# A change to a kernel

A Trainium2 kernel in raw Bass. Each change is traced through the code before it is run; then its result is given, and at the end why.

## The reference

~~~python
import numpy as np
import jax
import jax.numpy as jnp
def _softmax(x, axis=-1):
    return jax.nn.softmax(x, axis=axis)
def _gelu(x):
    return jax.nn.gelu(x, approximate=True)
def _silu(x):
    return jax.nn.silu(x)
def _sigmoid(x):
    return jax.nn.sigmoid(x)
def _layernorm(x, axis=-1, eps=1e-05):
    m = jnp.mean(x, axis=axis, keepdims=True)
    v = jnp.var(x, axis=axis, keepdims=True)
    return (x - m) / jnp.sqrt(v + eps)
def _scatter_add(tgt, idx, src, axis=0):
    return tgt.at[idx].add(src)
def _segment_sum(src, seg, n):
    return jax.ops.segment_sum(src, seg, n)
kernel_name = 'mk_gnn_preln_d2_gnn_r64_27f813'
def setup_inputs(seed: int=0):
    np.random.seed(seed)
    _w = jnp.asarray
    def _rec_inputs():
        import jax
        import jax.numpy as jnp
        _gk = jax.random.key(seed)
        x = -0.0003929 + 0.9999 * jax.random.normal(jax.random.fold_in(_gk, 1), (256, 1024), jnp.float32)
        _s = jax.random.randint(jax.random.fold_in(_gk, 2), (4096,), 0, 256, jnp.int32)
        _d = jax.random.randint(jax.random.fold_in(_gk, 3), (4096,), 0, 256, jnp.int32)
        _loop = jnp.arange(256, dtype=jnp.int32)
        src = jnp.concatenate([_s, _d, _loop])
        dst = jnp.concatenate([_d, _s, _loop])
        _o = jnp.argsort(dst, stable=True)
        src = src[_o]
        dst = dst[_o]
        edge_weight = -0.000130211 + 0.031236 * jax.random.normal(jax.random.fold_in(_gk, 13), (8448,), jnp.float32)
        return (x, src, dst, edge_weight)
    x, src, dst, edge_weight = _rec_inputs()
    def _L0_gnn_setup():
        import jax, jax.numpy as jnp
        import numpy as np
        NH, NO = (64, 192)
        N = NH + NO
        E_HH, E_OO, E_HO = (128, 640, 256)
        E = E_HH + E_OO + E_HO
        D = 1024
        key = jax.random.key(seed)
        ks = jax.random.split(key, 12)
        w = lambda k, s: jax.random.normal(k, s, jnp.float32) * 0.02
        return {'n_f': jax.random.normal(ks[0], (N, D), jnp.float32), 'W_hh': w(ks[1], (2 * D, D)), 'b_hh': jnp.zeros((D,), jnp.float32), 'W_oo': w(ks[2], (2 * D, D)), 'b_oo': jnp.zeros((D,), jnp.float32), 'W_ho': w(ks[3], (2 * D, D)), 'b_ho': jnp.zeros((D,), jnp.float32), 'W_a': w(ks[4], (D, 1)), 'b_a': jnp.zeros((1,), jnp.float32), 'W_hn': w(ks[5], (2 * D, D)), 'b_hn': jnp.zeros((D,), jnp.float32), 'W_on': w(ks[6], (2 * D, D)), 'b_on': jnp.zeros((D,), jnp.float32), 'edge_src': jax.random.randint(ks[7], (E,), 0, N, jnp.int32), 'edge_dst': jax.random.randint(ks[8], (E,), 0, N, jnp.int32)}
    _L0_gnn_all = _L0_gnn_setup()
    _L0_gnn_in = {k: v for k, v in _L0_gnn_all.items() if k in ('W_hh', 'b_hh', 'W_oo', 'b_oo', 'W_ho', 'b_ho', 'W_a', 'b_a', 'W_hn', 'b_hn', 'W_on', 'b_on')}
    del _L0_gnn_all
    def _L1_gnn_setup():
        import jax, jax.numpy as jnp
        import numpy as np
        INDIM = 1024
        OUTDIM = 1024
        NNZ = 1024
        N = 50000
        key = jax.random.key(seed)
        k1, k2, k3, k4, k5 = jax.random.split(key, 5)
        x = jax.random.normal(k1, (N, INDIM), dtype=jnp.float32)
        stdv = np.sqrt(6.0 / (INDIM + OUTDIM))
        nnz_weight = jax.random.uniform(k2, (NNZ,), dtype=jnp.float32, minval=-stdv, maxval=stdv)
        bias = jax.random.normal(k3, (OUTDIM,), dtype=jnp.float32) * 0.02
        row = jax.random.randint(k4, (NNZ,), 0, OUTDIM, dtype=jnp.int64)
        col = jax.random.randint(k5, (NNZ,), 0, INDIM, dtype=jnp.int64)
        edge_index = jnp.stack([row, col])
        return {'x': x, 'nnz_weight': nnz_weight, 'bias': bias, 'edge_index': edge_index}
    _L1_gnn_all = _L1_gnn_setup()
    _L1_gnn_in = {k: v for k, v in _L1_gnn_all.items() if k in ('bias',)}
    del _L1_gnn_all
    return {'x': x, 'src': src, 'dst': dst, 'edge_weight': edge_weight, 'L0_gnn_W_hh': _L0_gnn_in['W_hh'], 'L0_gnn_b_hh': _L0_gnn_in['b_hh'], 'L0_gnn_W_oo': _L0_gnn_in['W_oo'], 'L0_gnn_b_oo': _L0_gnn_in['b_oo'], 'L0_gnn_W_ho': _L0_gnn_in['W_ho'], 'L0_gnn_b_ho': _L0_gnn_in['b_ho'], 'L0_gnn_W_a': _L0_gnn_in['W_a'], 'L0_gnn_b_a': _L0_gnn_in['b_a'], 'L0_gnn_W_hn': _L0_gnn_in['W_hn'], 'L0_gnn_b_hn': _L0_gnn_in['b_hn'], 'L0_gnn_W_on': _L0_gnn_in['W_on'], 'L0_gnn_b_on': _L0_gnn_in['b_on'], 'L1_gnn_bias': _L1_gnn_in['bias']}
def reference(x, src, dst, edge_weight, L0_gnn_W_hh, L0_gnn_b_hh, L0_gnn_W_oo, L0_gnn_b_oo, L0_gnn_W_ho, L0_gnn_b_ho, L0_gnn_W_a, L0_gnn_b_a, L0_gnn_W_hn, L0_gnn_b_hn, L0_gnn_W_on, L0_gnn_b_on, L1_gnn_bias):
    import jax
    import jax.numpy as jnp
    def _L0_gnn_ref(n_f, W_hh, b_hh, W_oo, b_oo, W_ho, b_ho, W_a, b_a, W_hn, b_hn, W_on, b_on, edge_src, edge_dst):
        import jax, jax.numpy as jnp
        import numpy as np
        NH, NO = (64, 192)
        N = NH + NO
        E_HH, E_OO, E_HO = (128, 640, 256)
        E = E_HH + E_OO + E_HO
        D = 1024
        feat = jnp.concatenate([n_f[edge_src], n_f[edge_dst]], axis=1)
        e_hh = jax.nn.relu(feat[:E_HH] @ W_hh + b_hh)
        e_oo = jax.nn.relu(feat[E_HH:E_HH + E_OO] @ W_oo + b_oo)
        e_ho = jax.nn.relu(feat[E_HH + E_OO:] @ W_ho + b_ho)
        e_f = jnp.concatenate([e_hh, e_oo, e_ho], axis=0)
        logit = (e_f @ W_a + b_a)[:, 0]
        m = jax.lax.stop_gradient(jax.ops.segment_max(logit, edge_dst, num_segments=N))
        ex = jnp.exp(logit - m[edge_dst])
        den = jax.ops.segment_sum(ex, edge_dst, num_segments=N)
        alpha = ex / den[edge_dst]
        z_f = jax.ops.segment_sum(alpha[:, None] * n_f[edge_src], edge_dst, num_segments=N)
        nf2 = jnp.concatenate([n_f, z_f], axis=1)
        h_new = jax.nn.relu(nf2[:NH] @ W_hn + b_hn)
        o_new = jax.nn.relu(nf2[NH:] @ W_on + b_on)
        return jnp.concatenate([h_new, o_new], axis=0)
    def _L1_gnn_ref(x, nnz_weight, bias, edge_index):
        import jax, jax.numpy as jnp
        import numpy as np
        INDIM = 1024
        OUTDIM = 1024
        NNZ = 1024
        N = 50000
        row, col = (edge_index[0], edge_index[1])
        W = jnp.zeros((OUTDIM, INDIM), dtype=nnz_weight.dtype).at[row, col].add(nnz_weight)
        return x @ W.T + bias
    edge_index = jnp.stack([src, dst])
    h = jnp.maximum(_layernorm(x, axis=-1), 0.0)
    x = x + _L0_gnn_ref(h, L0_gnn_W_hh, L0_gnn_b_hh, L0_gnn_W_oo, L0_gnn_b_oo, L0_gnn_W_ho, L0_gnn_b_ho, L0_gnn_W_a, L0_gnn_b_a, L0_gnn_W_hn, L0_gnn_b_hn, L0_gnn_W_on, L0_gnn_b_on, src, dst)
    h = jnp.maximum(_layernorm(x, axis=-1), 0.0)
    x = x + _L1_gnn_ref(h, edge_weight, L1_gnn_bias, edge_index)
    return x
_drawn_inputs = setup_inputs
def setup_inputs(seed=0):
    import zlib
    import numpy as np
    out = dict(_drawn_inputs(seed))
    spreads = {'L0_gnn_b_hh': (0.0, 2.0),
     'L0_gnn_b_oo': (0.0, 2.0),
     'L0_gnn_b_ho': (0.0, 0.8),
     'L0_gnn_b_hn': (0.0, 0.1),
     'L0_gnn_b_on': (0.0, 0.1)}
    factors = {'L0_gnn_W_hh': 21.838,
     'L0_gnn_W_oo': 8.0,
     'L0_gnn_W_ho': 8.0,
     'L0_gnn_W_a': 8.0,
     'L1_gnn_bias': 2.968}
    for name, (base, spread) in spreads.items():
        noise = np.random.default_rng([zlib.crc32(name.encode()), seed]).standard_normal(out[name].shape)
        drawn = base * np.exp(spread * noise) if base else spread * noise
        out[name] = jnp.asarray(drawn.astype(out[name].dtype))
    for name, factor in factors.items():
        out[name] = (out[name] * factor).astype(out[name].dtype)
    return out
~~~

## The kernel

This version passes the check below. Parts that the changes do not touch are left out, as marked.

~~~python
import concourse.bass as bass
from concourse import mybir
from contextlib import ExitStack
P = 128
N = 256
NT = N // P
D = 1024
KC = D // P
HALF = 512
E = 8448
ET = E // P
NH = 64
OO_TILES = 5
# ... lines 14 to 16 left out
LOT = 3
# ... lines 18 to 24 left out
LOTS = lots()
NLOTS = len(LOTS)
EARLY = list(range(1 + OO_TILES))
# ... lines 28 to 48 left out
NEG = -3.0e38
# ... lines 50 to 54 left out
def gnn_block(nc, x, edge_ids, edge_w, weights, bias_rows, w_a, b_a, l1_bias, out):
# ... lines 56 to 60 left out
    p_ho = nc.dram_tensor("p_ho", (N, D), f32, kind="Internal").ap()
    q_ho = nc.dram_tensor("q_ho", (N, D), f32, kind="Internal").ap()
    p_oo = nc.dram_tensor("p_oo", (N, D), f32, kind="Internal").ap()
    q_oo = nc.dram_tensor("q_oo", (N, D), f32, kind="Internal").ap()
    by_tile = lambda t: t.rearrange("(a p) d -> p a d", p=P)
    ctx = ExitStack()
    with ctx:
        sb = lambda name, shape, dt: ctx.enter_context(nc.sbuf_tensor(name, shape, dt))
        pb = lambda name, shape, dt: ctx.enter_context(nc.psum_tensor(name, shape, dt))
        sem = lambda name: ctx.enter_context(nc.semaphore(name))
        def shared(*makes):
            with ExitStack() as part:
                return [part.enter_context(nc.sbuf_tensor(*m)) for m in makes]
# ... lines 74 to 77 left out
        T = sb("T", [P, 4, NT, D], f32)
        brep, inv, off, Z, Ex = shared(("brep", [P, D], f32), ("inv", [P, NT, N], f32), ("off", [P, NT, N], f32),
# ... lines 80 to 87 left out
        xs, h = shared(("xs", [P, NT, D], f32), ("h", [P, NT, D], f32))
# ... lines 89 to 91 left out
        biases = sb("biases", [LOW0 + 32, D], f32r)
        selr = sb("selr", [LOW0 + 32, BIASES], f32r)
        ids = sb("ids", [P, ET, 2], i32)
        idf = sb("idf", [P, ET, 2], f32)
        ewh = sb("ewh", [P, ET], f32r)
        ewl = sb("ewl", [P, ET], f32r)
        sel = sb("sel", [LOW0 + 32, BIASES], f32)
        ident = sb("ident", [P, P], f32)
        iota = sb("iota", [P, N], f32)
        zero = sb("zero", [P, HALF], bf16)
        bar = sb("bar", [P, 1], f32)
        st = sb("st", [P, NT, 2, 6], f32)
        mv = sb("mv", [P, NT, 2], f32)
        sd = sb("sd", [P, NT], f32)
# ... lines 106 to 111 stand in the diff
        lgl = sb("lgl", [P, 2, LOT], f32r)
        brow, ew = shared(("brow", [LOW0 + 32, D], f32), ("ew", [P, ET], f32))
        few = sb("few", [P, 2, NT, N], f32)
        L_few = sb("L_few", [P, 2, NT, N], f32)
        mx = sb("mx", [P, 2, NT], f32)
        nm = sb("nm", [P, 2, NT], f32)
        ed = sb("ed", [P, NT], f32)
        fall = sb("fall", [P, NT], f32)
        ohd = sb("ohd", [P, RING, N], f32r)
        ohs = sb("ohs", [P, RING, N], f32r)
        A = sb("A", [P, NT, N], f32)
        den = sb("den", [P, NT], f32)
        psG = pb("psG", [P, 4, HALF], f32)
        psB = pb("psB", [P, 2, HALF], f32)
        psA = pb("psA", [P, NT, N], f32)
        psW = pb("psW", [P, NT, N], f32)
        psC = psB[:, 0, :].rearrange("p (c n) -> p c n", n=N)
# ... lines 129 to 131 left out
        s_x = [sem(f"x_in{t}") for t in range(NT)]
        s_ids, s_ew, s_wa, s_small = map(sem, ("ids_in", "ew_in", "wa_in", "small_in"))
        s_w = [sem(f"w_in{i}") for i in range(WSLOTS)]
        s_hi, s_lo, s_wused = sem("w_high_made"), sem("w_low_made"), sem("w_used")
        s_lb, s_const, s_eps, s_pool = sem("l1_bias_in"), sem("const_made"), sem("eps_made"), sem("pool_step")
        s_idf = sem("ids_as_float")
        s_hst, s_hg = sem("h_stored"), [sem("hsrc_in"), sem("hdst_in")]
        s_tab = [sem("p_ho_stored"), sem("q_ho_stored"), sem("p_oo_stored"), sem("q_oo_stored")]
        s_gp = [sem(f"p_rows{i}") for i in range(NP)]
        s_gq = [sem(f"q_rows{i}") for i in range(NQ)]
        s_sum, s_used = sem("rows_added"), sem("rows_used")
        s_v = sem("vector_step")
        s_h, s_hT, s_hTc, s_hTl, s_hTf = sem("h_made"), sem("hT_made"), sem("hT_high"), sem("hT_low"), sem("hT_copied")
        s_hsT, s_hsTc = sem("hsT_made"), sem("hsT_copied")
        s_evac = sem("unit_copied")
        s_ewh, s_bh, s_bl = sem("weights_high"), sem("biases_high"), sem("biases_low")
        s_hh, s_split = sem("hh_logit"), sem("logits_split")
        s_ohs, s_ohd = sem("src_onehot"), sem("dst_onehot")
        s_wprod, s_lprod = sem("weight_products"), sem("logit_products")
        s_counted, s_placed = sem("edges_counted"), sem("logits_placed")
        s_few, s_Lfew = sem("few_counts_copied"), sem("few_logits_copied")
        s_ef, s_exf = sem("few_exp_in"), sem("few_exp_out")
        s_ed, s_ex, s_fall = sem("exp_in"), sem("exp_out"), sem("max_fall_out")
        s_alpha = sem("A_over_den")
        s_xlo, s_ylo = sem("x_again"), sem("tail_columns_ready")
        s_AT, s_ATc, s_up = sem("AT_made"), sem("AT_copied"), sem("update_made")
# ... lines 158 to 163 stand in the diff
        def _(sp):
            for t in range(NT):
                sp.dma_start(xs[:, t, :], by_tile(x)[:, t, :]).then_inc(s_x[t], 16)
# ... lines 167 to 176 left out
            for q in range(WSLOTS, CHUNKS):
                if q - WSLOTS < SPLIT:
                    sp.wait_ge(s_lo, q - WSLOTS + 1)
                else:
                    sp.wait_ge(s_wused, uses_before(q))
                load(q)
                if q == 2 * WSLOTS:
                    sp.dma_start(wa[:, :], w_a.broadcast_to((P, D))).then_inc(s_wa, 16)
            sp.wait_ge(s_wused, uses_before(CHUNKS))
            sp.dma_start(brep[:, :], l1_bias.broadcast_to((P, D))).then_inc(s_lb, 16)
            sp.wait_ge(s_tab[2], 16)
            sp.dma_start(x1[:, :, :], by_tile(x)).then_inc(s_xlo, 16)
            for n, t in enumerate(TAIL):
                sp.wait_ge(s_ylo, n + 1)
                sp.dma_start(by_tile(out)[:, t, N:D], x1[:, t, N:D]).then_inc(s_out, 16)
            for n, t in enumerate(TAIL):
                sp.wait_ge(s_o, n + 1)
                sp.dma_start(by_tile(out)[:, t, 0:N], x1[:, t, 0:N]).then_inc(s_out, 16)
            sp.wait_ge(s_out, 16 * 2 * NT)
# ... lines 196 to 201 stand in the diff
            nc.gpsimd.memset(zero[:, :], 0.0)
            nc.gpsimd.iota(iota[:, :], pattern=[[1, N]], base=0, channel_multiplier=0,
# ... lines 204 to 218 left out
                                             ).then_inc(s_hg[c], 16)
            def p_rows(i):
# ... lines 221 to 227 stand in the diff
                t = GATHERED[i]
                if t == 1:
                    pool.wait_ge(s_tab[2], 16)
                nc.gpsimd.indirect_dma_start(out=Gp[:, i % NP, :], out_offset=None, in_=p_oo if t <= OO_TILES else p_ho,
                                             in_offset=bass.IndirectOffsetOnAxis(ap=ids[:, t, 0:1], axis=0)
                                             ).then_inc(s_gp[i % NP], 16)
            def q_rows(i):
# ... lines 235 to 241 stand in the diff
                nc.gpsimd.indirect_dma_start(out=Gq[:, i % NQ, :], out_offset=None, in_=q_oo if t <= OO_TILES else q_ho,
                                             in_offset=bass.IndirectOffsetOnAxis(ap=ids[:, t, 1:2], axis=0)
# ... lines 244 to 250 left out
                p_rows(i)
        @block.scalar
# ... lines 253 to 262 stand in the diff
            act.dma_start(by_tile(h_rows), h[:, :, :]).then_inc(s_hst, 16)
            def high(q):
                act.wait_ge(s_w[q % WSLOTS], 16 * (q // WSLOTS + 1))
                if q >= WSLOTS:
                    act.wait_ge(s_wused, q - WSLOTS + 1)
                nc.scalar.copy(Wh[:, q % WSLOTS, :], W[:, q % WSLOTS, :]).then_inc(s_hi, 1)
# ... lines 269 to 274 stand in the diff
                    nc.scalar.copy(T[:, table, b // 2, b % 2 * HALF:(b % 2 + 1) * HALF], psG[:, b, :]
                                   ).then_inc(s_evac, 1)
            def store(copied, table, dram, stored):
                act.wait_ge(s_evac, copied)
                act.dma_start(by_tile(dram), T[:, table, :, :]).then_inc(stored, 16)
            for b in range(4):
                highs(b, b + 1)
                act.wait_ge(s_hT, b + 1)
                nc.scalar.copy(hTh[:, 2 * b:2 * b + 2, :], hT_banks[b].rearrange("p (k n) -> p k n", n=N)
                               ).then_inc(s_hTc, 1)
            highs(4, 6)
            for b in range(4):
                act.wait_ge(s_hTl, b + 1)
                nc.scalar.copy(hT[:, 2 * b:2 * b + 2, :], hT_banks[b].rearrange("p (k n) -> p k n", n=N)
                               ).then_inc(s_hTf, 1)
            act.wait_ge(s_ew, 16)
            nc.scalar.copy(ewh[:, :], ew[:, :]).then_inc(s_ewh, 1)
            act.wait_ge(s_small, 48)
            nc.scalar.copy(biases[:, :], brow[:, :]).then_inc(s_bh, 1)
# ... lines 294 to 309 stand in the diff
                    act.wait_ge(s_ohs, first + i + 1)
                    if w >= WRING:
                        act.wait_ge(s_counted, w - WRING + 1)
                    for half, val in enumerate((ewh, ewl)):
                        last = nc.scalar.activation(RW[:, w % WRING, half, :], ohs[:, (first + i) % RING, :].bitcast(f32),
                                                    ACT.Copy, scale=val[:, t:t + 1].bitcast(f32))
                    last.then_inc(s_wprod, 1)
            def logit_products(g):
                act.wait_ge(s_split, g + 1)
                for i, t in enumerate(LOTS[g]):
# ... lines 320 to 322 left out
                    for half, val in enumerate((lgh, lgl)):
                        last = nc.scalar.activation(RL[:, n % LRING, half, :],
# ... lines 325 to 330 stand in the diff
            weight_products(0, EARLY)
            for kind, seen in enumerate((1, len(EARLY))):
                act.wait_ge(s_counted, seen)
                nc.scalar.copy(few[:, kind, :, :], psC).then_inc(s_few, 1)
# ... lines 335 to 342 stand in the diff
                    nc.scalar.copy(L_few[:, g // LAST_OO, :, :], psF).then_inc(s_Lfew, 1)
                done += JOBS_IN[g]
                if g - LAST_OO == 2:
                    act.wait_ge(s_ef, 1)
                    for c in range(NT):
                        nc.scalar.activation(L_few[:, :, c, :], L_few[:, :, c, :], ACT.Exp, bias=nm[:, 0, c:c + 1]
                                             ).then_inc(s_exf, 1)
# ... lines 350 to 359 stand in the diff
                nc.scalar.activation(Ex[:, c, :], Z[:, c, :], ACT.Exp, bias=nm[:, 1, c:c + 1]).then_inc(s_ex, 1)
            act.wait_ge(s_ed, 2)
            nc.scalar.activation(fall[:, :], ed[:, :], ACT.Exp).then_inc(s_fall, 1)
            nc.scalar.activation(warm[:, :], epst[:, :], ACT.Sqrt)
            act.wait_ge(s_counted, ET)
            nc.scalar.copy(Wd[:, :, :], psW[:, :, :]).then_inc(s_Wd, 1)
            for j in range(NT):
                act.wait_ge(s_AT, j + 1)
                nc.scalar.copy(AT[:, j, :], psB[:, j, 0:N]).then_inc(s_ATc, 1)
            for n, t in enumerate(TAIL):
                act.wait_ge(s_st2, n + 1)
                nc.scalar.activation(sd[:, t:t + 1], mv[:, t, 1:2], ACT.Sqrt, bias=epst[:, 0:1]).then_inc(s_sd2, 1)
                act.wait_ge(s_nb2, n + 1)
                nc.scalar.activation(h2[:, t, :], x1[:, t, 0:N], ACT.Relu, bias=nb[:, t:t + 1],
                                     scale=rs[:, t:t + 1]).then_inc(s_h2, 1)
                act.wait_ge(s_h2T, n + 1)
                nc.scalar.copy(h2T[:, :, t * P:(t + 1) * P], psB[:, t, 0:N].rearrange("p (j n) -> p j n", n=P)
                               ).then_inc(s_h2Tc, 1)
        @block.vector
        def _(dve):
            steps = [0]
            def mark(ins):
                steps[0] += 1
                ins.then_inc(s_v, 1)
# ... lines 384 to 400 stand in the diff
                                        ALU.subtract).then_inc(s_lo, 1)
            for b in range(4):
                low(b)
                dve.wait_ge(s_hTc, b + 1)
                nc.vector.tensor_tensor(hTl[:, 2 * b:2 * b + 2, :], hT_banks[b].rearrange("p (k n) -> p k n", n=N),
                                        hTh[:, 2 * b:2 * b + 2, :].bitcast(f32), ALU.subtract).then_inc(s_hTl, 1)
            for q in range(4, KC):
                low(q)
            dve.wait_ge(s_bh, 2)
# ... lines 410 to 416 stand in the diff
            dve.wait_ge(s_wa, 16)
            dve.wait_ge(s_small, 48)
            dve.wait_ge(s_const, 1)
            dve.wait_ge(s_idf, 1)
            def onehot(n, tile):
                if RING <= n < RING + len(EARLY):
                    dve.wait_ge(s_counted, n + 1 - RING)
                elif n >= RING:
                    dve.wait_ge(s_placed, n + 1 - RING - len(EARLY))
# ... lines 426 to 429 left out
            def total(i):
                dve.wait_ge(s_gp[i % NP], 16 * (i // NP + 1))
                dve.wait_ge(s_gq[i % NQ], 16 * (i // NQ + 1))
                nc.vector.tensor_tensor(Gp[:, i % NP, :], Gp[:, i % NP, :], Gq[:, i % NQ, :], ALU.add).then_inc(s_sum, 1)
            def logit(i, col):
                dve.wait_ge(s_sum, i + 1)
                nc.vector.scalar_tensor_tensor(out=Gp[:, i % NP, :], in0=Gp[:, i % NP, :], scalar=0.0, in1=wa[:, :],
                                               op0=ALU.max, op1=ALU.mult, accum_out=col).then_inc(s_used, 1)
            def hh_logit(col):
                dve.wait_ge(s_wused, SPLIT + HH)
                both = psG[:, 0:2, :].rearrange("p b d -> p (b d)")
                nc.vector.scalar_tensor_tensor(out=both, in0=both, scalar=0.0, in1=wa[:, :], op0=ALU.max, op1=ALU.mult,
                                               accum_out=col).then_inc(s_hh, 1)
            def lot_onehots(g, k0, k1):
                if g < NLOTS:
                    for k in range(k0, min(k1, len(LOTS[g]))):
                        onehot(ENTRY[g] + k, LOTS[g][k])
            def lot_start(g):
                if g < NLOTS and LOTS[g][0]:
                    total(PLACE[LOTS[g][0]])
            def lot_logits(g):
# ... lines 451 to 457 stand in the diff
                    else:
                        hh_logit(col)
            def lot_split(g):
                size = len(LOTS[g])
                if LOTS[g][0]:
                    dve.wait_ge(s_used, PLACE[LOTS[g][-1]] + 1)
                else:
                    dve.wait_ge(s_hh, 1)
                if g >= 2:
                    dve.wait_ge(s_lprod, LTH[LOTS[g - 2][-1]] + 1)
                chain(nc.vector.tensor_scalar(lgh[:, g % 2, 0:size], lg[:, g % 2, 0:size], bar[:, 0:1], None, ALU.add))
                nc.vector.scalar_tensor_tensor(out=lgl[:, g % 2, 0:size], in0=lg[:, g % 2, 0:size], scalar=bar[:, 0:1],
                                               in1=lgh[:, g % 2, 0:size].bitcast(f32), op0=ALU.add, op1=ALU.subtract
                                               ).then_inc(s_split, 1)
            def few_max():
                dve.wait_ge(s_tab[3], 16)
                dve.wait_ge(s_few, 2)
                chain(nc.vector.tensor_scalar(inv_few[:, :, :, :], few[:, :, :, :], 1.0, None, ALU.max))
                chain(nc.vector.reciprocal(inv_few[:, :, :, :], inv_few[:, :, :, :]))
                dve.wait_ge(s_Lfew, 2)
                chain(nc.vector.tensor_tensor(L_few[:, :, :, :], L_few[:, :, :, :], inv_few[:, :, :, :], ALU.mult))
                chain(nc.vector.tensor_scalar(inv_few[:, :, :, :], few[:, :, :, :], 0.5, NEG, ALU.is_lt, ALU.mult))
                chain(nc.vector.tensor_tensor(L_few[:, :, :, :], L_few[:, :, :, :], inv_few[:, :, :, :], ALU.add))
                for c in range(NT):
                    last = mark(nc.vector.tensor_reduce(mx[:, 0, c:c + 1], L_few[:, :, c, :], AX.XY, ALU.max))
                dve.wait_ge(s_v, last)
                nc.vector.tensor_scalar(nm[:, 0, :], mx[:, 0, :], -1.0, None, ALU.mult).then_inc(s_ef, 1)
            def few_sums():
                dve.wait_ge(s_exf, NT)
                chain(nc.vector.tensor_tensor(L_few[:, :, :, :], L_few[:, :, :, :], few[:, :, :, :], ALU.mult))
                chain(nc.vector.tensor_tensor(A[:, :, :], L_few[:, 0, :, :], L_few[:, 1, :, :], ALU.add))
# ... lines 489 to 494 stand in the diff
                lot_start(g + 1)
                lot_split(g)
                if g - LAST_OO == 2:
# ... lines 498 to 515 stand in the diff
            nc.vector.tensor_tensor(ed[:, :], mx[:, 0, :], mx[:, 1, :], ALU.subtract).then_inc(s_ed, 1)
            for c in range(NT):
                dve.wait_ge(s_ex, c + 1)
                scaled = mark(nc.vector.tensor_tensor(Ex[:, c, :], Ex[:, c, :], psC[:, c, :], ALU.mult))
            dve.wait_ge(s_fall, 1)
            for c in range(NT):
                dve.wait_ge(s_v, scaled - NT + 1 + c)
                summed = mark(nc.vector.scalar_tensor_tensor(out=A[:, c, :], in0=A[:, c, :], scalar=fall[:, c:c + 1],
                                                             in1=Ex[:, c, :], op0=ALU.mult, op1=ALU.add,
                                                             accum_out=den[:, c:c + 1]))
            dve.wait_ge(s_v, summed)
            chain(nc.vector.tensor_scalar(den[:, :], den[:, :], 0.5, None, ALU.max))
            chain(nc.vector.reciprocal(den[:, :], den[:, :]))
            for c in range(NT):
                nc.vector.tensor_scalar(A[:, c, :], A[:, c, :], den[:, c:c + 1], None, ALU.mult).then_inc(s_alpha, 1)
            dve.wait_ge(s_lb, 16)
            dve.wait_ge(s_xlo, 16)
            for n, t in enumerate(TAIL):
                for half in range(2):
                    cols = slice(half * HALF, (half + 1) * HALF)
                    dve.wait_ge(s_up, 2 * n + half + 1)
                    chain(nc.vector.scalar_tensor_tensor(out=x1[:, t, cols], in0=psG[:, 2 * t + half, :], scalar=0.0,
                                                         in1=x1[:, t, cols], op0=ALU.max, op1=ALU.add))
                    chain(nc.vector.bn_stats(st[:, t, half, :], x1[:, t, cols]))
                nc.vector.bn_aggr(mv[:, t, :], st[:, t, :, :].rearrange("p b s -> p (b s)")).then_inc(s_st2, 1)
                dve.wait_ge(s_sd2, n + 1)
                chain(nc.vector.reciprocal(rs[:, t:t + 1], sd[:, t:t + 1]))
                nc.vector.scalar_tensor_tensor(out=nb[:, t:t + 1], in0=mv[:, t, 0:1], scalar=-1.0,
                                               in1=rs[:, t:t + 1], op0=ALU.mult, op1=ALU.mult).then_inc(s_nb2, 1)
            for n, t in enumerate(TAIL):
                nc.vector.tensor_tensor(x1[:, t, N:D], x1[:, t, N:D], brep[:, N:D], ALU.add).then_inc(s_ylo, 1)
                dve.wait_ge(s_h2, n + 1)
                chain(nc.vector.tensor_tensor(x1[:, t, 0:N], x1[:, t, 0:N], brep[:, 0:N], ALU.add))
            for n, t in enumerate(TAIL):
                dve.wait_ge(s_y, n + 1)
                nc.vector.tensor_tensor(x1[:, t, 0:N], x1[:, t, 0:N], (psW, psA)[t][:, 0, :], ALU.add).then_inc(s_o, 1)
# ... lines 552 to 561 stand in the diff
                                                   h[:, t, k * P:(k + 1) * P], ident[:, :])
                    if t == NT - 1:
# ... lines 564 to 589 stand in the diff
                                     skip_group_check=True)
            everyone = slice(0, P)
# ... lines 592 to 598 stand in the diff
                    clear(whole(psA))
            pe.wait_ge(s_bl, 1)
            pe.wait_ge(s_bh, 2)
# ... lines 602 to 608 stand in the diff
                        pe.wait_ge(s_hg[r // 2], 16)
                    if r >= 2:
                        pe.wait_ge(s_hsTc, r - 1)
# ... lines 612 to 618 left out
            def place(maps, bank, slot):
                for c in range(NT):
                    for m in maps:
                        ins = nc.tensor.matmul(bank[:, c, :], ohd[:, slot, c * P:(c + 1) * P], m,
                                               start=False, stop=False, skip_group_check=True)
                return ins
            def count(first, tiles):
                for i, t in enumerate(tiles):
                    slot, w = (first + i) % RING, NTH[t]
                    pe.wait_ge(s_ohs, first + i + 1)
                    pe.wait_ge(s_ohd, first + i + 1)
                    if t == 1:
                        pe.wait_ge(s_few, 1)
                    elif t == HO[0]:
                        pe.wait_ge(s_few, 2)
                    if t <= 1 or t == HO[0]:
                        clear(psB[:, 0, :])
                    place([ohs[:, slot, :]], psC, slot)
                    pe.wait_ge(s_wprod, w + 1)
                    place([RW[:, w % WRING, half, :] for half in range(2)], psW, slot).then_inc(s_counted, 1)
            def lot_count(g):
                if g < NLOTS and LOTS[g][0] > OO_TILES:
                    count(ENTRY[g], LOTS[g])
            def lot_place(g):
                for i, t in enumerate(LOTS[g]):
                    n = LTH[t]
                    if t == 0:
                        clear(psB[:, 1, :])
                    elif t == 1:
                        pe.wait_ge(s_Lfew, 1)
                        clear(psB[:, 1, :])
                    bank = psF if t <= OO_TILES else psA
                    pe.wait_ge(s_lprod, n + 1)
# ... lines 652 to 658 stand in the diff
                    chunk_in(q)
                    for half in range(2):
                        last = nc.tensor.matmul(psG[:, half, :], hsT[:, c, k, :],
# ... lines 662 to 669 stand in the diff
                    q = SPLIT + HH + j
                    s = q % WSLOTS
# ... lines 672 to 685 stand in the diff
                    last.then_inc(s_wused, 1)
                    return
                q = SPLIT + HH + PLAIN + 2 * k
# ... lines 689 to 696 stand in the diff
                                     start=False, stop=False, skip_group_check=True)
                chunk_in(q + 1)
                for half in range(2):
                    cols = slice(half * HALF, (half + 1) * HALF)
                    nc.tensor.matmul(psG[0:NH, half, :], hT[:, k, 0:NH], W[:, hn, cols],
                                     start=False, stop=False, skip_group_check=True)
# ... lines 703 to 715 stand in the diff
                    pe.wait_ge(s_alpha, c + 1)
# ... lines 717 to 723 stand in the diff
                        for rows, v in parts:
                            last = nc.tensor.matmul(psG[rows, 2 * t + half, :],
                                                    AT[:, j, t * P + rows.start:t * P + rows.stop],
                                                    T[:, v, j, half * HALF:(half + 1) * HALF],
# ... lines 728 to 766 left out
~~~

## The check

Each version is built for the chip and then run in the instruction-level simulator with its race detector on. The run must end, and the outputs must be finite and agree with the reference within bounds. A version can fail by a data race, a semaphore race, a deadlock, NaN or inf, wrong values, a read of memory that it has not written, or a refusal by the build. The simulator fills memory that was never written with NaN and refuses most reads of bytes that still belong to an earlier tile.

## Change 1, to the kernel above

~~~diff
--- before.py
+++ after.py
@@ -106,6 +106,8 @@
         rs = sb("rs", [P, NT], f32)
         nb = sb("nb", [P, NT], f32)
         epst = sb("epst", [P, 1], f32)
+        minus = sb("minus", [P, 1], f32)
+        large = sb("large", [P, 1], f32)
         warm = sb("warm", [P, 1], f32)
         lg = sb("lg", [P, 2, LOT], f32)
         lgh = sb("lgh", [P, 2, LOT], f32r)
@@ -158,6 +160,8 @@
         s_Wd, s_st2, s_sd2, s_nb2, s_h2 = sem("Wd_copied"), sem("var2"), sem("std2"), sem("norm2"), sem("h2_made")
         s_h2T, s_h2Tc, s_y, s_o, s_out = sem("h2T_made"), sem("h2T_copied"), sem("y_made"), sem("out_ready"), sem("out_stored")
         s_var, s_sd, s_nb = sem("var1"), sem("std1"), sem("norm1")
+        s_half, s_evd = sem("first_rows_ready"), sem("odd_banks_copied")
+        s_cm = sem("counts_guarded")
         ALL_JOBS = SPLIT + HH + JOBS
         block = ctx.enter_context(nc.Block())
         @block.sync
@@ -196,6 +200,8 @@
         @block.gpsimd
         def _(pool):
             nc.gpsimd.memset(epst[:, :], EPS).then_inc(s_eps, 1)
+            nc.gpsimd.memset(minus[:, :], -1.0)
+            nc.gpsimd.memset(large[:, :], -NEG)
             nc.gpsimd.memset(ident[:, :], 0.0).then_inc(s_pool, 1)
             nc.gpsimd.memset(sel[:, :], 0.0).then_inc(s_pool, 1)
             nc.gpsimd.memset(brow[:, :], 0.0).then_inc(s_pool, 1)
@@ -221,7 +227,7 @@
                 if i >= NP:
                     pool.wait_ge(s_used, i - NP + 1)
                 elif i == 0:
-                    pool.wait_ge(s_tab[0], 16)
+                    pool.wait_ge(s_tab[0], 32)
                     pool.wait_ge(s_hT, 4)
                 elif i == NP - 2:
                     pool.wait_ge(s_hsT, 4)
@@ -235,7 +241,7 @@
                 if i >= NQ:
                     pool.wait_ge(s_sum, i - NQ + 1)
                 elif i == 0:
-                    pool.wait_ge(s_tab[1], 16)
+                    pool.wait_ge(s_tab[1], 32)
                 t = GATHERED[i]
                 if t == 1:
                     pool.wait_ge(s_tab[3], 16)
@@ -253,10 +259,10 @@
         def _(act):
             act.wait_ge(s_eps, 1)
             nc.scalar.activation(warm[:, :], epst[:, :], ACT.Sqrt)
-            act.wait_ge(s_var, NT)
-            nc.scalar.activation(sd[:, :], mv[:, :, 1], ACT.Sqrt, bias=epst[:, 0:1]).then_inc(s_sd, 1)
             for t in range(NT):
-                act.wait_ge(s_nb, 1)
+                act.wait_ge(s_var, t + 1)
+                nc.scalar.activation(sd[:, t:t + 1], mv[:, t, 1:2], ACT.Sqrt, bias=epst[:, 0:1]).then_inc(s_sd, 1)
+                act.wait_ge(s_nb, t + 1)
                 nc.scalar.activation(h[:, t, :], xs[:, t, :], ACT.Relu, bias=nb[:, t:t + 1],
                                      scale=rs[:, t:t + 1]).then_inc(s_h, 1)
             act.wait_ge(s_h, NT)
@@ -269,6 +275,16 @@
             def highs(q0, q1):
                 for q in range(q0, q1):
                     high(q)
+            def evac_even(unit):
+                for t in range(NT):
+                    if t == 0:
+                        act.wait_ge(s_half, unit + 1)
+                    else:
+                        act.wait_ge(s_wused, (unit + 1) * KC)
+                    nc.scalar.copy(T[:, unit, t, 0:HALF], psG[:, 2 * t, :]).then_inc(s_evac, 1)
+                    act.wait_ge(s_evac, 2 * unit + t + 1)
+                    act.wait_ge(s_evd, 2 * unit + t + 1)
+                    act.dma_start(by_tile((p_ho, q_ho)[unit])[:, t, :], T[:, unit, t, :]).then_inc(s_tab[unit], 16)
             def evac(jobs, table):
                 act.wait_ge(s_wused, jobs)
                 for b in range(2 * NT):
@@ -294,16 +310,14 @@
             act.wait_ge(s_const, 1)
             nc.scalar.copy(selr[:, :], sel[:, :]).then_inc(s_bh, 1)
             highs(6, KC + 3)
-            evac(KC, 0)
-            store(4, 0, p_ho, s_tab[0])
+            evac_even(0)
             highs(KC + 3, KC + 4)
             for r in range(4):
                 highs(KC + 4 + r, KC + 5 + r)
                 act.wait_ge(s_hsT, r + 1)
                 nc.scalar.copy(hsT[:, r // 2, 4 * (r % 2):4 * (r % 2) + 4, :],
                                psB[:, r % 2, :].rearrange("p (k e) -> p k e", e=P)).then_inc(s_hsTc, 1)
-            evac(2 * KC, 1)
-            store(8, 1, q_ho, s_tab[1])
+            evac_even(1)
             def weight_products(first, tiles):
                 for i, t in enumerate(tiles):
                     w = NTH[t]
@@ -325,6 +339,11 @@
                                                     ohs[:, (ENTRY[g] + i) % RING, :].bitcast(f32), ACT.Copy,
                                                     scale=val[:, g % 2, i:i + 1].bitcast(f32))
                     last.then_inc(s_lprod, 1)
+            def guard_counts():
+                act.wait_ge(s_counted, ET)
+                act.wait_ge(s_wused, ALL_JOBS)
+                nc.scalar.activation(inv[:, :, :], psC, ACT.Relu, bias=minus[:, 0:1]).then_inc(s_cm, 1)
+                nc.scalar.activation(off[:, :, :], psC, ACT.Relu, bias=large[:, 0:1], scale=NEG).then_inc(s_cm, 1)
             def lot_weights(g):
                 if LOTS[g][0] > OO_TILES:
                     weight_products(ENTRY[g], LOTS[g])
@@ -335,8 +354,12 @@
             lot_weights(0)
             done = 0
             for g in range(NLOTS):
-                if g + 1 < NLOTS:
+                if g + 1 < NLOTS - 1:
                     lot_weights(g + 1)
+                if g == NLOTS - 3:
+                    lot_weights(g + 2)
+                elif g == NLOTS - 2:
+                    guard_counts()
                 logit_products(g)
                 if g == HH_LOT or g == LAST_OO:
                     act.wait_ge(s_placed, LTH[LOTS[g][-1]] + 1)
@@ -350,10 +373,10 @@
                 if JOBS_IN[g] and done % KC == 0 and done < JOBS:
                     u = done // KC - 1
                     if u < 2:
-                        act.wait_ge(s_tab[u], 16)
+                        act.wait_ge(s_tab[u], 32)
                     evac(SPLIT + HH + done, u)
                     if u < 2:
-                        store(12 + 4 * u, u, (p_oo, q_oo)[u], s_tab[2 + u])
+                        store(8 + 4 * u, u, (p_oo, q_oo)[u], s_tab[2 + u])
             act.wait_ge(s_tab[3], 16)
             act.wait_ge(s_ed, 1)
             for c in range(NT):
@@ -384,17 +407,25 @@
                 return steps[0]
             def chain(ins):
                 dve.wait_ge(s_v, mark(ins))
-            def norm(rows, t, var_sem):
-                for b in range(2):
-                    chain(nc.vector.bn_stats(st[:, t, b, :], rows[:, t, b * HALF:(b + 1) * HALF]))
-                nc.vector.bn_aggr(mv[:, t, :], st[:, t, :, :].rearrange("p b s -> p (b s)")).then_inc(var_sem, 1)
-            for t in range(NT):
-                dve.wait_ge(s_x[t], 16)
-                norm(xs, t, s_var)
-            dve.wait_ge(s_sd, 1)
-            chain(nc.vector.reciprocal(rs[:, :], sd[:, :]))
-            nc.vector.scalar_tensor_tensor(out=nb[:, :], in0=mv[:, :, 0], scalar=-1.0, in1=rs[:, :],
-                                           op0=ALU.mult, op1=ALU.mult).then_inc(s_nb, 1)
+            def half_stats(t, b):
+                chain(nc.vector.bn_stats(st[:, t, b, :], xs[:, t, b * HALF:(b + 1) * HALF]))
+            def variance(t):
+                nc.vector.bn_aggr(mv[:, t, :], st[:, t, :, :].rearrange("p b s -> p (b s)")).then_inc(s_var, 1)
+            def norm(t):
+                dve.wait_ge(s_sd, t + 1)
+                chain(nc.vector.reciprocal(rs[:, t:t + 1], sd[:, t:t + 1]))
+                nc.vector.scalar_tensor_tensor(out=nb[:, t:t + 1], in0=mv[:, t, 0:1], scalar=-1.0, in1=rs[:, t:t + 1],
+                                               op0=ALU.mult, op1=ALU.mult).then_inc(s_nb, 1)
+            dve.wait_ge(s_x[0], 16)
+            half_stats(0, 0)
+            half_stats(0, 1)
+            variance(0)
+            dve.wait_ge(s_x[1], 16)
+            half_stats(1, 0)
+            norm(0)
+            half_stats(1, 1)
+            variance(1)
+            norm(1)
             def low(q):
                 dve.wait_ge(s_hi, q + 1)
                 nc.vector.tensor_tensor(Wl[:, q % WSLOTS, :], W[:, q % WSLOTS, :], Wh[:, q % WSLOTS, :].bitcast(f32),
@@ -410,7 +441,16 @@
             low_rows = slice(LOW0, LOW0 + 32)
             nc.vector.tensor_tensor(biases[low_rows, :], brow[low_rows, :], biases[low_rows, :].bitcast(f32),
                                     ALU.subtract).then_inc(s_bl, 1)
+            def evac_odd(unit):
+                for t in range(NT):
+                    if t == 0:
+                        dve.wait_ge(s_half, unit + 1)
+                    else:
+                        dve.wait_ge(s_wused, (unit + 1) * KC)
+                    nc.vector.tensor_copy(T[:, unit, t, HALF:D], psG[:, 2 * t + 1, :]).then_inc(s_evd, 1)
             for k in range(KC):
+                if k == 3:
+                    evac_odd(0)
                 low(KC + k)
             dve.wait_ge(s_ewh, 1)
             chain(nc.vector.tensor_tensor(ewl[:, :], ew[:, :], ewh[:, :].bitcast(f32), ALU.subtract))
@@ -451,7 +491,10 @@
                 for k, t in enumerate(LOTS[g]):
                     if t and k:
                         total(PLACE[t])
-                    lot_onehots(g + 1, k, k + 1 if k + 1 < len(LOTS[g]) else LOT)
+                    if g < NLOTS - 2:
+                        lot_onehots(g + 1, k, k + 1 if k + 1 < len(LOTS[g]) else LOT)
+                    if g == NLOTS - 3 and k + 1 == len(LOTS[g]):
+                        lot_onehots(g + 2, 0, LOT)
                     col = lg[:, g % 2, k:k + 1]
                     if t:
                         logit(PLACE[t], col)
@@ -489,6 +532,7 @@
             for n, t in enumerate(EARLY):
                 onehot(n, t)
             lot_onehots(0, 0, LOT)
+            evac_odd(1)
             lot_start(0)
             for g in range(NLOTS):
                 lot_logits(g)
@@ -498,18 +542,16 @@
                     few_max()
                 elif g - LAST_OO == 3:
                     few_sums()
-            dve.wait_ge(s_wused, ALL_JOBS)
-            dve.wait_ge(s_counted, ET)
-            chain(nc.vector.tensor_scalar(inv[:, :, :], psC, 1.0, None, ALU.max))
+            dve.wait_ge(s_cm, 2)
+            chain(nc.vector.tensor_scalar(inv[:, :, :], inv[:, :, :], 1.0, None, ALU.add))
             chain(nc.vector.reciprocal(inv[:, :, :], inv[:, :, :]))
-            chain(nc.vector.tensor_scalar(off[:, :, :], psC, 0.5, NEG, ALU.is_lt, ALU.mult))
             dve.wait_ge(s_placed, ET)
             for c in range(NT):
                 scaled = mark(nc.vector.tensor_tensor(Z[:, c, :], psA[:, c, :], inv[:, c, :], ALU.mult))
             for c in range(NT):
                 dve.wait_ge(s_v, scaled - NT + 1 + c)
                 largest = mark(nc.vector.tensor_tensor_reduce(out=Z[:, c, :], in0=Z[:, c, :], in1=off[:, c, :], scale=1.0,
-                                                              scalar=mx[:, 0, c:c + 1], op0=ALU.add, op1=ALU.max,
+                                                              scalar=mx[:, 0, c:c + 1], op0=ALU.subtract, op1=ALU.max,
                                                               accum_out=mx[:, 1, c:c + 1]))
             dve.wait_ge(s_v, largest)
             nc.vector.tensor_scalar(nm[:, 1, :], mx[:, 1, :], -1.0, None, ALU.mult).then_inc(s_ed, 1)
@@ -552,10 +594,9 @@
         @block.tensor
         def _(pe):
             pe.wait_ge(s_const, 1)
-            for b in range(4):
-                for t in range(NT):
-                    if b == 0:
-                        pe.wait_ge(s_h, t + 1)
+            for t in range(NT):
+                pe.wait_ge(s_h, t + 1)
+                for b in range(4):
                     for i in range(2):
                         k = 2 * b + i
                         last = nc.tensor.transpose(hT_banks[b][:, (2 * i + t) * P:(2 * i + t + 1) * P],
@@ -564,26 +605,28 @@
                         last.then_inc(s_hT, 1)
             def clear(bank):
                 nc.tensor.matmul(bank, zero[:, 0:P], zero[:, :], start=True, stop=False, skip_group_check=True)
-            def free(bank, copied):
-                if copied is not None:
-                    pe.wait_ge(s_evac, copied + bank + 1)
-            def split_chunk(q, k, opened, copied):
+            def free(bank, unit):
+                if unit < 2:
+                    pe.wait_ge(s_evd if bank % 2 else s_evac, 2 * unit + bank // 2 + 1)
+                else:
+                    pe.wait_ge(s_evac, 4 * unit - 4 + bank + 1)
+            def split_chunk(q, k, opened):
                 pe.wait_ge(s_lo, q + 1)
                 s = q % WSLOTS
                 for t in range(NT):
                     cols = slice(t * P, (t + 1) * P)
                     for n, (lhs, rhs) in enumerate(((hTh, Wh), (hTh, Wl), (hTl, Wh))):
                         for half in range(2):
-                            if k == 0 and n == 0 and not opened:
-                                free(2 * t + half, copied)
                             ins = nc.tensor.matmul(psG[:, 2 * t + half, :], lhs[:, k, cols],
                                                    rhs[:, s, half * HALF:(half + 1) * HALF],
                                                    start=not opened and k == 0 and n == 0,
                                                    stop=k == KC - 1 and n == 2, skip_group_check=True)
+                    if k == KC - 1 and t == 0:
+                        ins.then_inc(s_half, 1)
                 ins.then_inc(s_wused, 1)
-            def bias(row, rows, bank, copied):
+            def bias(row, rows, bank, unit):
                 for half in range(2):
-                    free(bank + half, copied)
+                    free(bank + half, unit)
                     nc.tensor.matmul(psG[rows, bank + half, :],
                                      selr[:, row:row + 1].broadcast_to((LOW0 + 32, rows.stop - rows.start)),
                                      biases[:, half * HALF:(half + 1) * HALF], start=True, stop=False,
@@ -592,7 +635,7 @@
             for k in range(KC):
                 if k % 2 == 0:
                     pe.wait_ge(s_hTl, k // 2 + 1)
-                split_chunk(k, k, False, None)
+                split_chunk(k, k, False)
                 if k == 4:
                     pe.wait_ge(s_hTf, 4)
                     clear(whole(psW))
@@ -602,7 +645,7 @@
             bias(0, everyone, 0, 0)
             bias(0, everyone, 2, 0)
             for k in range(KC):
-                split_chunk(KC + k, k, True, None)
+                split_chunk(KC + k, k, True)
                 r = k
                 if r < 4:
                     if r % 2 == 0:
@@ -652,7 +695,7 @@
                     place([RL[:, n % LRING, half, :] for half in range(2)], bank, (ENTRY[g] + i) % RING
                           ).then_inc(s_placed, 1)
             pe.wait_ge(s_hsTc, 4)
-            bias(1, everyone, 0, 4)
+            bias(1, everyone, 0, 1)
             for c in range(2):
                 for k in range(KC):
                     q = SPLIT + c * KC + k
@@ -662,8 +705,15 @@
                                                 W[:, q % WSLOTS, half * HALF:(half + 1) * HALF],
                                                 start=False, stop=c == 1 and k == KC - 1, skip_group_check=True)
                     last.then_inc(s_wused, 1)
-                    if k % 2 and c * KC + k >= 5:
-                        count((c * KC + k - 5) // 2, EARLY[(c * KC + k - 5) // 2:(c * KC + k - 5) // 2 + 1])
+                    i = c * KC + k - 2
+                    if 0 <= i < len(EARLY):
+                        count(i, EARLY[i:i + 1])
+                    elif i == 7:
+                        lot_count(0)
+                    elif i == 10:
+                        lot_count(1)
+                    elif i == 11:
+                        lot_place(0)
             def job(j):
                 u, k = divmod(j, KC)
                 if u < 4:
@@ -672,14 +722,15 @@
                     chunk_in(q)
                     if u == 0 and k == 0:
                         pe.wait_ge(s_hh, 1)
-                        pe.wait_ge(s_evac, 8)
+                        free(2, 1)
+                        free(3, 1)
                     if u == 1 and k == 0:
                         for t in range(NT):
-                            bias(4, everyone, 2 * t, 8)
+                            bias(4, everyone, 2 * t, 2)
                     for t in range(NT):
                         for half in range(2):
                             if u > 1 and k == 0:
-                                free(2 * t + half, 4 + 4 * u)
+                                free(2 * t + half, 1 + u)
                             last = nc.tensor.matmul(psG[:, 2 * t + half, :], hT[:, k, t * P:(t + 1) * P],
                                                     W[:, s, half * HALF:(half + 1) * HALF],
                                                     start=u != 1 and k == 0, stop=k == KC - 1, skip_group_check=True)
@@ -689,8 +740,8 @@
                 on, hn = q % WSLOTS, (q + 1) % WSLOTS
                 if k == 0:
                     for t in range(NT):
-                        bias(3, everyone, 2 * t, 20)
-                    bias(2, slice(0, NH), 0, 20)
+                        bias(3, everyone, 2 * t, 5)
+                    bias(2, slice(0, NH), 0, 5)
                 chunk_in(q)
                 for half in range(2):
                     nc.tensor.matmul(psG[:, 2 + half, :], hT[:, k, P:N], W[:, on, half * HALF:(half + 1) * HALF],
@@ -703,13 +754,15 @@
                     last = nc.tensor.matmul(psG[NH:P, half, :], hT[:, k, NH:P], W[:, on, cols],
                                             start=False, stop=False, skip_group_check=True)
                 last.then_inc(s_wused, 1)
-            lot_count(0)
             pe.wait_ge(s_hTf, 4)
             jobs = iter(range(JOBS))
-            for g in range(NLOTS):
+            for g in range(1, NLOTS):
                 for _ in range(JOBS_IN[g]):
                     job(next(jobs))
-                lot_count(g + 1)
+                if g < NLOTS - 2:
+                    lot_count(g + 1)
+                if g == NLOTS - 3:
+                    lot_count(g + 2)
                 lot_place(g)
             for j in range(NT):
                 for c in range(NT):
@@ -717,7 +770,7 @@
                     last = nc.tensor.transpose(psB[:, j, c * P:(c + 1) * P], A[:, c, j * P:(j + 1) * P], ident[:, :])
                 last.then_inc(s_AT, 1)
             pe.wait_ge(s_ATc, NT)
-            pe.wait_ge(s_evac, 24)
+            pe.wait_ge(s_evac, 20)
             for t, parts in ((1, ((everyone, 3),)), (0, ((slice(0, NH), 2), (slice(NH, P), 3)))):
                 for half in range(2):
                     for j in range(NT):
~~~

### Trace

1. The hunks, in order.
- New SBUF tiles `minus`, `large` ([P,1] f32); new semaphores `s_half`, `s_evd`, `s_cm`.
- Pool: two memsets, `minus` = -1 and `large` = 3e38, with no increment; `s_tab[0]`, `s_tab[1]` waits go from 16 to 32.
- Act: the first norm runs per tile on `s_var`, `s_sd`, `s_nb`; `evac_even` copies `psG` banks 0 and 2 into `T` and stores per tile; it replaces `evac`/`store` for units 0 and 1.
- Act: `guard_counts` writes `inv`, `off` from `psC`; `lot_weights` for the last lot moves earlier; store counts go from 12+4u to 8+4u.
- Dve: the norm is split; `evac_odd` copies banks 1 and 3; the last lot's onehots move earlier; `inv` is built from `s_cm`; the reduce uses subtract.
- Pe: transposes run t outer; `free` takes a unit; `s_half` is raised in `split_chunk`; `count` runs earlier within the hh loop; `lot_count(0)`, `lot_count(1)`, `lot_place(0)` move into the hh loop; the lot loop starts at 1; the final `s_evac` wait is 20.

2. First norm. Dve `variance(0)` gives `s_var` 1, act Sqrt gives `s_sd` 1, `norm(0)` gives `s_nb` 1, act Relu gives `s_h` 1; tile 1 repeats at 2. `mv[:, t]` is read by `norm(t)` after `s_sd` ≥ t+1, which follows `bn_aggr`. Each semaphore has one incrementing engine. No cycle. The transposes raise `s_hT` only under `if t == NT - 1`, so four increments remain, each after both tiles of bank b are written.

3. `s_evac` counts. `evac_even(0)` gives 1, 2; `evac_even(1)` gives 3, 4. `evac` for u = 0..3 gives 5–8, 9–12, 13–16, 17–20. `store(8 + 4*u)` is 8 and 12, matching. `free` for unit 2 waits 4·2−4+bank+1 = 5..8; unit 3 (u = 2) waits 9..12; unit 4 waits 13..16; unit 5 waits 17..20; the final wait is 20. For unit 0, bank 0 waits `s_evac` 1, bank 1 `s_evd` 1, bank 2 `s_evac` 2, bank 3 `s_evd` 2; unit 1 waits 3, 3, 4, 4. All agree.

4. `s_half`. Are banks 0 and 1 complete when it fires? It sits on the last matmul of t = 0 at k = 7; t = 1 then writes banks 2 and 3 only. The Trainium skill, "TensorE: Matmul & The Clock Gate", states that matmuls finish in program order, so both banks are done. Act reads bank 0, dve bank 1: no shared bank. The next write, `bias`, waits on `free`. Unit 1 ends at job 16 = (1+1)·8 on `s_wused`.

5. Stores. `act.wait_ge(s_evd, 2*unit+t+1)` covers the dve half before the DMA. Two DMAs share `s_tab[unit]`, and every printed wait on them is now 32, the full count: both in pool and in `act.wait_ge(s_tab[u], 32)` before `T[:, u]` is overwritten. Cycle test for `evac_odd(0)`: dve reaches it after `low(10)`, which needs `high(10)`, and `highs(6, KC + 3)` precedes `evac_even(0)`. Pe needs only `s_lo` 8 for `s_wused` 8. It resolves.

6. `minus` and `large`. They are written on pool after the instruction that carries `s_eps`, so `s_eps` does not cover them. Act reads them after `act.wait_ge(s_const, 1)`. The increment of `s_const` and the pool waits on `s_pool` stand in left-out lines 204–218. The three following memsets raise `s_pool`; whether that orders the two unmarked memsets is not shown, as with `zero`, whose cover is also unprinted.

7. `guard_counts` values. Relu(c−1)+1 equals max(c,1) for whole counts. For `off`: c = 0 gives 3e38; c = 1 gives −3e38+3e38 = 0; c = 2 gives −6e38+3e38 = −3e38 under the single-rounding FMA that the Trainium skill, "ScalarE: Activation LUTs", describes; c = 3 gives −9e38+3e38 = −6e38, beyond the fp32 range, so −inf enters the Relu. Are such counts present? `psC` holds counts per (dst, src) pair over the HO tiles: 60 tiles × 128 = 7680 edges over about 233 × 256 ≈ 59,600 pairs, mean about 0.13. The share with count ≥ 2 is near 0.8 %, several hundred pairs; count ≥ 3 is near 0.03 %, some twenty pairs. The overflow occurs on the way for certain. A Relu of −inf giving 0 leaves `off` finite and right; without fusing, c = 2 overflows as well. The Trainium skill does not say what Relu's special result for −inf is. The old line, `is_lt` times `NEG`, never overflowed. Then Z − `off` is −3e38 at empty pairs, the same as before.

8. `inv`, `off` aliasing. They come from a `shared(...)` call whose bytes overlay another group; line 80–87 is left out. The old writer waited `s_wused` ≥ ALL_JOBS and `s_counted` ≥ ET; `guard_counts` keeps both. Now the writer is act at g = NLOTS−2, while dve still handles two lots with `Gp`, `Gq`, `wa`. The kept `s_wused` wait points to the weight ring as the overlaid group; the printed lines show no overlap with live tiles.

9. `psC` bank. Act reads `psB[:, 0]` after the last count; dve reads it later after `s_cm` 2 and `s_ex`. Pe writes it again only after `s_alpha`. `psA` and `psF` are other banks. Act's two reads are complete before dve touches the bank.

10. Cycle at the tail. `guard_counts` needs all counts and jobs before `logit_products(NLOTS−2)`. Pe at g = NLOTS−3 runs `lot_count` for NLOTS−2 and NLOTS−1, then `lot_place(NLOTS−3)`. Act at that g issues `lot_weights(NLOTS−2)` and `lot_weights(NLOTS−1)` before `logit_products(NLOTS−3)`. Dve emits the onehots of lot NLOTS−1 before `lot_split(NLOTS−3)`; each waits `s_placed` ≥ n+1−RING−6. That needs only lots up to NLOTS−4 if RING holds three lots, up to 9 slots. RING, LOTS and JOBS_IN are left out. Jobs must end by g = NLOTS−2 on pe, before `lot_place(NLOTS−2)`; jobs in the last lot would close a cycle.

11. Head of the pe loop. `count(0..5)` run at i = 0..5 (c·8+k = 2..7), `lot_count(0)` at 9, `lot_count(1)` at 12, `lot_place(0)` at 13. Dve: onehots for EARLY and lot 0, then `evac_odd(1)`; `bias(1, everyone, 0, 1)` needs `s_evd` 3. Onehots with n ≥ RING in the first 6+3 entries would wait on counts that pe issues after that bias; with RING ≥ 9 none does. Lot 0 must not be the hh lot, since `hh_logit` needs job 32. Skipping g = 0 drops JOBS_IN[0] jobs unless it is 0; act's evac test uses the same table. `lot_place(0)` needs `logit_products(0)`, which follows the two `few` copies at `s_counted` 1 and 6, both met.

12. Weighing. The counts of steps 3–5 close. The ring and job questions of steps 10–11 rest on unprinted constants and show no fault. The one printed hazard certain on every schedule is the overflow in `scale=NEG`, which the Relu in the same instruction clamps before anything is written. The riskiest new access is the act write of `inv`/`off`, closed by `act.wait_ge(s_wused, ALL_JOBS)` and `act.wait_ge(s_counted, ET)`. The forecast is a pass, with a tail deadlock or a race on `minus`/`large` as the next candidates.

Verdict before the run: it passes the check (chance of passing: 57 in 100).

### Result

The version produced NaN or inf.

~~~text
NonfiniteError: dt.float32@psB_set:[[1024, 128], [1, 512]]_scaled_and_biased has 458 nonfinite elements, 0.6988525390625%
~~~

## Trying a fix

Step 7 found it but took the Relu as cover: the 458 nonfinite elements, 0.699% of the [128, 512] view of `psB`, fit its unfused share of counts of at least 2, caught before the Relu. One repair is a slope and bias finite for every count, cancelling exactly at 1.

~~~diff
--- before.py
+++ after.py
@@ -202,5 +202,5 @@
             nc.gpsimd.memset(epst[:, :], EPS).then_inc(s_eps, 1)
             nc.gpsimd.memset(minus[:, :], -1.0)
-            nc.gpsimd.memset(large[:, :], -NEG)
+            nc.gpsimd.memset(large[:, :], 2.0 ** 100)
             nc.gpsimd.memset(ident[:, :], 0.0).then_inc(s_pool, 1)
             nc.gpsimd.memset(sel[:, :], 0.0).then_inc(s_pool, 1)
@@ -344,5 +344,5 @@
                 act.wait_ge(s_wused, ALL_JOBS)
                 nc.scalar.activation(inv[:, :, :], psC, ACT.Relu, bias=minus[:, 0:1]).then_inc(s_cm, 1)
-                nc.scalar.activation(off[:, :, :], psC, ACT.Relu, bias=large[:, 0:1], scale=NEG).then_inc(s_cm, 1)
+                nc.scalar.activation(off[:, :, :], psC, ACT.Relu, bias=large[:, 0:1], scale=-(2.0 ** 100)).then_inc(s_cm, 1)
             def lot_weights(g):
                 if LOTS[g][0] > OO_TILES:
~~~

With 2 to the power 100, about 1.27e30, every product with a count here stays finite, and a count of 1 cancels exactly. Empty pairs still lie far below any logit, so their exponentials vanish and `psC` multiplies them by zero. `NEG` stays for the few counts. No space or semaphore changes. The remaining risk is a later fault at the tail, such as a race on `inv` and `off`, that this stop hid; a pass is likelier. Chance of passing: 88 in 100.

The patched version passed the check.

The pass confirms that the finite slope and bias cure the overflow; the patched version was not run on a chip. The guard stays on act and dve keeps `ALU.subtract`. Given up is the mask's size: empty pairs now stand near −1.27e30, above the `NEG` that fills rows without few counts. Each node's self loop supplies a real logit to the maximum. No run tested the other hunks alone. It was step 12, not step 7, that took the Relu as cover; step 7 left open what the Relu makes of −inf.

## Why change 1 failed

The deciding rule comes from the message and the check: an infinity in the scaled and biased value fails the run, even ahead of a clamp. Before the change `ALU.is_lt` came first, so `NEG` only ever met 0 or 1.

On a chip (not run), one fused rounding leaves a count of 2 finite; from 3, −inf selects a per-function special result, so harm is unsettled.

The trace in hindsight. Step 7 found the line and wrote "The overflow occurs on the way for certain". Step 12 then set it aside as an overflow "which the Relu in the same instruction clamps before anything is written". That assumed two unchecked things: that only written values are tested, and that Relu maps −inf to 0, which step 7 had left open. The check lists NaN or inf as a failure of its own beside wrong values, so a fault certain on every schedule should have ranked first.

The run bears out the "without fusing" branch of step 7, in which a count of 2 already overflows; its fused branch is the one for a chip.

The doubts of steps 6, 8, 10 and 11 concern orderings that the patched version keeps, those of the unmarked memsets of `minus` and `large` among them, and it passes.

To carry over. When a compare-and-multiply mask is rewritten as an activation with a scale near the fp32 limit, evaluate scale × input, and that product plus the bias, for the largest input that the data can hold. An inf before the function fails this check even where the function would clamp it.
